# A change to a kernel

A Trainium2 kernel in raw Bass. Each change is traced through the code before it is run; then its result is given, and at the end why.

## The inputs

From the reference program:

~~~python
kernel_name = 'mk_adaln_d2_jaxref_r8_e8c1d2'
~~~

The reference program's inputs, by name, type and shape:

~~~text
L0_attn_x: float32 [8, 1024, 128]
L0_attn_W_in: float32 [128, 512]
L0_attn_conv_w: float32 [256, 1, 4]
L0_attn_conv_b: float32 [256]
L0_attn_W_x: float32 [256, 33]
L0_attn_W_dt: float32 [1, 256]
L0_attn_b_dt: float32 [256]
L0_attn_A_log: float32 [256, 16]
L0_attn_D_param: float32 [256]
L0_attn_W_out: float32 [256, 128]
L0_ffn_router_w: float32 [128, 8]
L0_ffn_w1: float32 [8, 128, 128]
L0_ffn_w2: float32 [8, 128, 128]
L0_ffn_shared_gate_up: float32 [128, 256]
L0_ffn_shared_down: float32 [128, 128]
L0_ffn_shared_gate_w: float32 [128, 1]
L0_c: float32 [8, 128]
L0_wmod: float32 [128, 768]
L1_attn_W_in: float32 [256, 128]
L1_attn_conv_w: float32 [128, 3]
L1_attn_W_x: float32 [96, 128]
L1_attn_W_dt: float32 [128, 64]
L1_attn_b_dt: float32 [128]
L1_attn_A_log: float32 [128, 16]
L1_attn_D_param: float32 [128]
L1_attn_W_C: float32 [128, 16]
L1_attn_W_out: float32 [128, 128]
L1_ffn_gate_w: float32 [8, 128]
L1_ffn_gate_b: float32 [8]
L1_ffn_expert_w: float32 [8, 128, 128]
L1_ffn_expert_b: float32 [8, 128]
L1_c: float32 [8, 128]
L1_wmod: float32 [128, 768]
~~~

## The kernel

This version passes the check below. Parts that the changes do not touch are left out, as marked.

~~~python
from contextlib import ExitStack
import concourse.bass as bass
from concourse import mybir
F32 = mybir.dt.float32
ALU = mybir.AluOpType
ACT = mybir.ActivationFunctionType
AX = mybir.AxisListType
P = 128
NB = 8
T = 1024
D = 128
DI = 256
NS = 16
# ... lines 14 to 20 left out
SHI = 4
SLO = NS // SHI
R = P // SLO
KPH = P // R
# ... lines 25 to 30 left out
S0 = KPH * H0 * NC * SHI
S1 = KPH * NC * SHI
KS0 = S0 // SHI
# ... lines 34 to 37 left out
def adaln_blocks(nc, x_in, w, rows0_dram, rows1_dram, comb0_dram, comb1_dram, gates_dram, out):
    with ExitStack() as ctx:
# ... lines 40 to 103 left out
        xs = sb("xs", [P, H0, T])
        zs = sb("zs", [P, H0, T])
        xs1 = sb("xs1", [P, T])
        zs1 = sb("zs1", [P, T])
        conv0_bc = zs[:, 0, :].rearrange("p (k d) -> p k d", k=TAPS0)
        conv1_bc = zs[:, 1, 0:TAPS1 * D].rearrange("p (k d) -> p k d", k=TAPS1)
        xdbl = sb("xdbl", [1 + 2 * NS, T])
# ... lines 111 to 113 left out
        dtx1 = sb("dtx1", [P, T])
# ... lines 115 to 152 left out
        mm = ps("mm", [P, MB, CH])
# ... lines 154 to 167 left out
        s_in_act = sem("s_in_act")
# ... lines 169 to 172 left out
        s_dtpre = sem("s_dtpre")
        s_pre = sem("s_pre")
# ... lines 175 to 188 left out
        s_carry = sem("s_carry")
        s_hc = sem("s_hc")
        s_hsum = sem("s_hsum")
        s_y1 = sem("s_y1")
        s_y2 = sem("s_y2")
        s_wg = sem("s_wg")
        s_out0 = sem("s_out0")
        s_xr0 = sem("s_xr0")
        s_cy = sem("s_cy")
        s_out1 = sem("s_out1")
        s_o1 = sem("s_o1")
        s_o1T = sem("s_o1T")
        s_xr2 = sem("s_xr2")
        s_lg = sem("s_lg")
        s_route = sem("s_route")
        s_ex = sem("s_ex")
        s_sg = sem("s_sg")
        s_combT = sem("s_combT")
        s_combT_act = sem("s_combT_act")
        s_crow = [sem(f"s_crow{i}") for i in range(3)]
        s_h1 = sem("s_h1")
        s_h1a = sem("s_h1a")
        s_sh = sem("s_sh")
        s_hw = sem("s_hw")
        s_hws = sem("s_hws")
        s_hwu = sem("s_hwu")
        s_hw1 = sem("s_hw1")
        s_ffn = sem("s_ffn")
        s_xr1 = sem("s_xr1")
        s_xo = sem("s_xo")
        s_store = [sem(f"s_store{c}") for c in range(NC)]
        N_CONST = 9 + NE + 1 + KPH + SLO + TAPS0 + TAPS1
        N_COPIED = 6
        N_MODS = N_COPIED + 4 + 4
        N_SETUP = N_MODS + 3 * 2 + 3 * 4
        IN0, SCAN0, ROUTE0, MOE0, IN1, SCAN1, TAIL1, MOE1 = \
            "in0", "scan0", "route0", "moe0", "in1", "scan1", "tail1", "moe1"
        LAG = {IN0: 0, SCAN0: 1, ROUTE0: 1, MOE0: 2, IN1: 2, SCAN1: 2, TAIL1: 3, MOE1: 3}
        STEPS = S0 + S1
        N_MOE1, N_IN0, N_IN1, N_MOE0 = range(4)
        NORM_MODS = {N_MOE0: (0, 3, ROUTE0), N_MOE1: (1, 3, MOE1), N_IN1: (1, 0, IN1), N_IN0: (0, 0, IN0)}
        IN_1 = {("xs", c): 2 * H0 + c for c in range(NC)} | {("zs", c): 2 * H0 + NC + c for c in range(NC)}
        IN_0 = {(what, c, m): c * (2 * H0 + 2 * NC) + H0 * k + m
                for c in range(NC) for k, what in enumerate(("xs", "zs")) for m in range(H0)}
        XDBL_1 = {c: 1 + c for c in range(NC)}
        XDBL_0 = {0: 0, 1: 1 + NC}
        DTPRE_1 = {c: H0 + c for c in range(NC)}
        DTPRE_0 = {(c, m): c * (H0 + NC) + m for c in range(NC) for m in range(H0)}
        N_ROUTE = (21, 19)
        ROUTE_FIRST = (N_ROUTE[1], 0)
        ROUTE_ORDER = (1, 0)
        EXP0 = NE + 1
        END1 = {NC - 1: 0} | {c: c + 1 for c in range(NC - 1)}
        Y0 = 1
        PLAN = []
        def plan(stage, engine, step, piece, *args):
            PLAN.append((step, stage, engine, piece, args))
        def plan_norm(stage, pos, steps, apart=0):
            plan(stage, "dve", steps[0], "stats", pos)
            plan(stage, "pool", steps[1], "rstd", pos)
            for c in range(NC):
                plan(stage, "act", steps[2], "norm", pos, c)
                plan(stage, "pe", steps[3] + apart * c, "xnT", pos, c)
                plan(stage, "act", steps[4] + apart * c, "hT", pos, c)
        def plan_router(stage, f, steps, apart=0):
            plan(stage, "pe", steps[0], "lg", f)
            plan(stage, "dve", steps[1], "route_max", f)
            plan(stage, "act", steps[2], "ex", f)
            plan(stage, "dve", steps[3], "route_first", f)
            plan(stage, "dve", steps[4], "route_second", f)
            for c in range(NC):
                plan(stage, "pe", steps[5] + apart * c, "combT", f, c)
                plan(stage, "act", steps[6] + apart * c, "combT", f, c)
                plan(stage, "sp", steps[6] + apart * c, "comb_store", f, c)
        def plan_end1(stage, c, steps):
            plan(stage, "dve", steps[0], "y_sum1", c)
            plan(stage, "pe", steps[1], "out1", c)
            plan(stage, "dve", steps[2], "gate1", c)
            plan(stage, "pe", steps[3], "out1_T", c)
            plan(stage, "dve", steps[4], "residual1", c)
# ... lines 269 to 275 stand in the diff
        plan(MOE1, "sp", 0, "gate_load", 2)
        plan(SCAN0, "pool", 4, "w_gate")
        def pair_step(k):
            return 4 * k + 2 * (k >= 3)
        for c in range(NC):
            for p in range((NE + 2) // 2):
                s = pair_step(c * (NE + 2) // 2 + p)
                for e in (2 * p, 2 * p + 1):
                    plan(MOE0, "pe", s, "h1", c, e)
                    if e < EXP0:
                        plan(MOE0, "act", s + 1, "silu_h", c, e)
                    if e < NE:
                        plan(MOE0, "dve", s + 3, "hw0", c, e)
                        plan(MOE0, "pe", s + 4, "second0", c, e)
                    if e < EXP0:
                        n = c * EXP0 + e - 3
                        cc, ee = n // EXP0, n % EXP0
                        r = 0 if n < 0 else pair_step(cc * (NE + 2) // 2 + ee // 2) + 3 + (ee == NE)
                        plan(MOE0, "sp", r, "comb_rep", c * EXP0 + e)
            plan(MOE0, "dve", s + 3, "shared", c)
            plan(MOE0, "pool", s + 4, "hws", c)
            plan(MOE0, "pe", s + 5, "second0", c, NE)
            plan(MOE0, "dve", s + 7, "scale", 0, c)
            plan(MOE0, "pool", s + 8, "moe_sum", 0, c)
            plan(SCAN0, "sp", s + 8, "load_again", c)
        plan_norm(MOE1, N_MOE1, (5, 7, 9, 12, 13))
        plan_router(MOE1, 1, (20, 21, 24, 26, 28, 40, 40), 1)
# ... lines 303 to 309 stand in the diff
        for c in range(NC):
            plan(IN1, "pe", 58, "xdbl1", c)
# ... lines 312 to 332 stand in the diff
                plan(IN0, "act", at_step["xs_act"], "silu0", "xs", c, m)
            for m in range(H0):
                plan(IN0, "pe", at_step["zs"], "in0", "zs", c, m)
                plan(IN0, "act", at_step["zs_act"], "silu0", "zs", c, m)
            plan(IN0, "pe", at_step["xdbl"], "xdbl0", c)
            plan(IN0, "act", at_step["xdbl"] + 1, "xdbl0", c)
            plan(IN0, "sp", at_step["xdbl"] + 1, "rows0", c)
            for m in range(H0):
                plan(IN0, "pe", at_step["dtpre"][m], "dtpre0", c, m)
                plan(IN0, "act", at_step["dtpre"][m] + 1, "relu_abs0", c, m)
            plan(IN0, "act", at_step["soft"], "soft0", c)
# ... lines 344 to 350 stand in the diff
            plan(MOE1, "pe", s + 1, "bias1", c)
            for e in range(NE):
                r = s + 1 + (5 * e) // 4
                plan(MOE1, "pool", r, "hw1", c, e)
                plan(MOE1, "pe", r + 1, "second1", c, e)
                plan(MOE1, "sp", r - 4 if c or e > 2 else s - 2, "comb_rep", NC * EXP0 + c * NE + e)
# ... lines 357 to 368 stand in the diff
        beside = {}
        for step, stage, engine, piece, args in sorted(PLAN, key=lambda p: p[0]):
            n = step + AHEAD[engine]
            n = min(max(n, -1), S0 - 1 if stage == IN1 else STEPS - 1)
            beside.setdefault((engine, n), []).append((stage, piece, args))
        def pieces(engine, n):
            return beside.get((engine, n), [])
        SIGNALS = {
            ("dve", "stats"): lambda pos: [(s_stats, 2)],
            ("dve", "route_max"): lambda f: [(s_route, 3)],
            ("dve", "route_first"): lambda f: [(s_route, 3 + 5)],
            ("dve", "route_second"): lambda f: [(s_route, N_ROUTE[f] - 11)],
            ("dve", "hw0"): lambda c, e: [(s_hw, 1)],
            ("dve", "shared"): lambda c: [(s_sh, 1)],
            ("dve", "scale"): lambda f, c: [(s_ffn, 1)],
            ("dve", "step0"): lambda c, m: [(s_dt, 1)],
            ("dve", "step1"): lambda c: [(s_dt, 1)],
            ("dve", "y_sum0"): lambda i: [(s_y1, 1)],
            ("dve", "y_sum1"): lambda c: [(s_cy, 1), (s_y1, 1)],
            ("dve", "residual0"): lambda c: [(s_xr0, 1)],
            ("dve", "gate1"): lambda c: [(s_o1, 1)],
            ("dve", "residual1"): lambda c: [(s_xr2, 1)],
            ("dve", SCAN0): lambda: [(s_u, S0), (s_scan, S0), (s_carry, S0 // SHI // NC)],
            ("dve", SCAN1): lambda: [(s_u, S1), (s_scan, S1), (s_carry, S1 // SHI // NC)],
            ("pool", "rstd"): lambda pos: [(s_rstd, 4)],
            ("pool", "w_gate"): lambda: [(s_wg, 1)],
            ("pool", "dtx0"): lambda c, m: [(s_dtx, 1)],
            ("pool", "dtx1"): lambda c: [(s_dtx, 1)],
            ("pool", "y_gated"): lambda i: [(s_y2, 1)],
            ("pool", "hw1"): lambda c, e: [(s_hw1, 1)],
            ("pool", "hws"): lambda c: [(s_hws, 1)],
            ("pool", "moe_sum"): lambda f, c: [(s_xo if f else s_xr1, 1)],
            ("pool", SCAN0): lambda: [(s_hc, S0)],
            ("pool", SCAN1): lambda: [],
            ("act", "norm"): lambda pos, c: [(s_xn, 1)],
            ("act", "hT"): lambda pos, c: [(s_hT, 1)],
            ("act", "silu0"): lambda what, c, m: [(s_in_act, 1)],
            ("act", "silu1"): lambda what, c: [(s_in_act, 1)],
            ("act", "xdbl0"): lambda c: [(s_xdbl_act, 1)],
            ("act", "xdbl1"): lambda c: [(s_xdbl_act, 1)],
            ("act", "cmat"): lambda c: [(s_cmat, 1)],
            ("act", "relu_abs0"): lambda c, m: [(s_pre, 2)],
            ("act", "relu_abs1"): lambda c: [(s_pre, 2)],
            ("act", "soft0"): lambda c: [(s_soft, 2)],
            ("act", "soft1"): lambda: [(s_soft, 2)],
            ("act", "ex"): lambda f: [(s_ex, 1)] + ([(s_sg, 1)] if f == 0 else []),
            ("act", "combT"): lambda f, c: [(s_combT_act, 1)],
            ("act", "silu_h"): lambda c, e: [(s_h1a, 1)],
            ("act", SCAN0): lambda: [(s_da, S0)],
            ("act", SCAN1): lambda: [(s_da, S1)],
            ("pe", "xnT"): lambda pos, c: [(s_xnT, 1)],
            ("pe", "in0"): lambda what, c, m: [(s_in, 1)],
            ("pe", "in1"): lambda what, c: [(s_in, 1)],
            ("pe", "xdbl0"): lambda c: [(s_xdbl, 1)],
            ("pe", "xdbl1"): lambda c: [(s_xdbl, 1)],
            ("pe", "cmat"): lambda c: [(s_cpe, 1)],
            ("pe", "dtpre0"): lambda c, m: [(s_dtpre, 1)],
            ("pe", "dtpre1"): lambda c: [(s_dtpre, 1)],
            ("pe", "lg"): lambda f: [(s_lg, 1)],
            ("pe", "combT"): lambda f, c: [(s_combT, 1)],
            ("pe", "h1"): lambda c, e: [(s_h1, 1)],
            ("pe", "second0"): lambda c, e: [(s_hwu, 1)],
            ("pe", "second1"): lambda c, e: [(s_hwu, 1)],
            ("pe", "bias1"): lambda c: [],
            ("pe", "out0"): lambda c: [(s_out0, 1)],
            ("pe", "out1"): lambda c: [(s_out1, 1)],
            ("pe", "out1_T"): lambda c: [(s_o1T, 1)],
            ("pe", SCAN0): lambda: [(s_dtxrep, S0 // SHI), (s_hsum, S0)],
            ("pe", SCAN1): lambda: [(s_dtxrep, S1 // SHI), (s_hsum, S1)],
            ("sp", "load_x"): lambda: [(s_x, 16)],
            ("sp", "load_again"): lambda c: [(s_again[c], 16)],
            ("sp", "rows0"): lambda c: [(s_rows0[c], 16)],
            ("sp", "rows1"): lambda: [(s_rows1, 16)],
            ("sp", "fill_b"): lambda lay, c: [(s_brep[lay][c], 16 * SLO)],
            ("sp", "fill_c"): lambda: [(s_crep, 16 * SLO)],
            ("sp", "comb_store"): lambda f, c: [(s_comb_row[f][c], 16)],
            ("sp", "comb_rep"): lambda n: [(s_crow[n % 3], 16)],
            ("sp", "gate_load"): lambda g: [(s_gate[g], 16)],
            ("sp", "store"): lambda c: [(s_store[c], 16)],
            ("sp", SCAN0): lambda: [(s_dtrep[i], S0 // SHI // 2 * SLO * 16) for i in range(2)],
            ("sp", SCAN1): lambda: [(s_dtrep[i], S1 // SHI // 2 * SLO * 16) for i in range(2)],
        }
        given = [SIGNALS[engine, piece](*args) for _, _, engine, piece, args in PLAN]
        given += [SIGNALS[engine, stage]() for engine in AHEAD for stage in (SCAN0, SCAN1)]
# ... lines 453 to 474 left out
        def bank_use(piece, args):
# ... lines 476 to 480 left out
            if piece in ("xdbl1", "xdbl0"):
                idx = (XDBL_1 if piece == "xdbl1" else XDBL_0)[args[0]]
                return ("xdbl", idx), s_xdbl_act, idx + 1
            if piece == "cmat":
                return ("cmat", args[0]), s_cmat, args[0] + 1
            if piece in ("dtpre1", "dtpre0"):
                idx = DTPRE_1[args[0]] if piece == "dtpre1" else DTPRE_0[args]
                return ("dtpre", idx), s_pre, 2 * (idx + 1)
# ... lines 489 to 517 left out
        bank = {}
        holder = [None] * MB
        order = [-1] * MB
        before = {}
        for n, (name, _, _) in enumerate(uses):
# ... lines 523 to 550 left out
        def _(sp_):
# ... lines 552 to 587 left out
            def fill_b(t, lay, c):
                cols = slice(CH * c, CH * c + CH)
                if lay:
                    wait_all((s_rows1, at(s_rows1, t, 16)), (s_u, at(s_u, t, S0 // NC * (c + 1))))
                    rep_rows(b_rep[:, c, :, :], rows1_dram, 0, s_brep[1][c], cols)
                elif c == 0:
                    wait_all((s_rows0[0], at(s_rows0[0], t, 16)), (s_u, at(s_u, t, S0 + S1 // NC)))
# ... lines 595 to 598 left out
            def fill_c(t):
                wait_all((s_rows0[0], at(s_rows0[0], t, 16)), (s_rows0[1], at(s_rows0[1], t, 16)),
                         (s_hc, at(s_hc, t, S0)))
                rep_rows(c_rep, rows0_dram, 1 + NS, s_crep, slice(0, T))
            def rows0(t, c):
# ... lines 604 to 606 left out
                sp_.dma_start(rows0_dram[:, cols], xdbl[:, cols]).then_inc(s_rows0[c], 16)
            def rows1(t):
                wait_all((s_xdbl_act, at(s_xdbl_act, t, XDBL_1[NC - 1] + 1)), (s_brep[1][0], at(s_brep[1][0], t, 0)),
                         (s_brep[1][1], at(s_brep[1][1], t, 0)))
                sp_.dma_start(rows1_dram, xdbl[0:NS, :]).then_inc(s_rows1, 16)
# ... lines 612 to 644 left out
            do = {"gate_load": gate_load, "fill_b": fill_b, "fill_c": fill_c, "rows0": rows0, "rows1": rows1, "comb_store": comb_store,
                  "comb_rep": comb_rep_row, "load_again": load_again, "load_x": load_x, "store": store}
            def one_pass(t, have):
                so_far = {}
                for n in range(-1, STEPS):
                    stage = SCAN0 if n < S0 else SCAN1
                    if n in (0, S0):
                        if stage not in have:
                            stand_in(sp_, t, so_far, "sp", stage, ())
                        add_up(so_far, "sp", stage, ())
                    if n >= 0 and n % SHI == 0 and stage in have:
                        rep_dt(t, n // SHI)
                    for of, piece, args in pieces("sp", n):
                        if of in have:
                            do[piece](t, *args)
                        else:
                            stand_in(sp_, t, so_far, "sp", piece, args)
                        add_up(so_far, "sp", piece, args)
# ... lines 663 to 666 left out
        def _(pool):
# ... lines 668 to 716 left out
            def dtx_0(t, c, m):
# ... lines 718 to 720 left out
                pool.wait_ge(s_in_act, at(s_in_act, t, IN_0["xs", c, m] + 1))
                pool.tensor_tensor(dtx[:, m, v], dt[:, m, v], xs[:, m, v], ALU.mult).then_inc(s_dtx, 1)
            def dtx_1(t, c):
                v = slice(CH * c, CH * c + CH)
                pool.wait_ge(s_dt, at(s_dt, t, c + 1))
                pool.wait_ge(s_in_act, at(s_in_act, t, IN_1["xs", c] + 1))
                pool.tensor_tensor(dtx1[:, v], dt1[:, v], xs1[:, v], ALU.mult).then_inc(s_dtx, 1)
            def y_gated(t, i):
# ... lines 729 to 732 left out
                pool.tensor_tensor(y2[:, m, :], y1[:], zs[:, m, CH * c:CH * c + CH], ALU.mult).then_inc(s_y2, 1)
# ... lines 734 to 753 left out
            do = {"w_gate": w_gate, "rstd": rstd_, "dtx0": dtx_0, "dtx1": dtx_1, "y_gated": y_gated, "hws": hws, "hw1": hw1,
                  "moe_sum": moe_sum}
            def one_pass(t, have):
# ... lines 757 to 761 left out
                for n in range(-1, STEPS):
                    if 0 <= n < S0 and SCAN0 in have:
# ... lines 764 to 777 left out
        def _(act):
# ... lines 779 to 784 left out
            def norm(t, pos, c):
                src = {N_MOE0: xr0, N_MOE1: xr2, N_IN1: xr1, N_IN0: xa}[pos]
# ... lines 787 to 792 left out
            def hT_(t, pos, c):
                lay, j, stage = NORM_MODS[pos]
                seq = seq_slice(t - LAG[stage])
                used, n = {N_MOE0: (s_in, IN_1["zs", NC - 1] + 1), N_MOE1: (s_hw1, 0), N_IN1: (s_h1, NC * (NE + 2)),
# ... lines 797 to 803 left out
                dst = {N_IN0: hTa, N_MOE1: hTb, N_IN1: hTc, N_MOE0: hTc}[pos]
                act.activation(dst[:, 3 + CH * c:3 + CH * c + CH], bank_of(("norm", pos, c)), ACT.Identity,
                               bias=mods[:, lay, j, seq], scale=mods[:, lay, j + 1, seq]).then_inc(s_hT, 1)
            def silu0(t, what, c, m):
# ... lines 808 to 810 left out
                if what == "xs":
# ... lines 812 to 814 left out
                dst = (xs if what == "xs" else zs)[:, m, CH * c:CH * c + CH]
                act.activation(dst, bank_of(("in", idx)), ACT.Silu, bias=conv_b0[:, m:m + 1] if what == "xs" else 0.0
                               ).then_inc(s_in_act, 1)
            def silu1(t, what, c):
                idx = IN_1[what, c]
                act.wait_ge(s_in, at(s_in, t, idx + 1))
                if what == "xs":
# ... lines 822 to 825 left out
                dst = (xs1 if what == "xs" else zs1)[:, CH * c:CH * c + CH]
                act.activation(dst, bank_of(("in", idx)), ACT.Silu).then_inc(s_in_act, 1)
            def xdbl_0(t, c):
                act.wait_ge(s_xdbl, at(s_xdbl, t, XDBL_0[c] + 1))
                act.wait_ge(s_rows1, at(s_rows1, t, 16 if c else 0))
                act.copy(xdbl[:, CH * c:CH * c + CH], bank_of(("xdbl", XDBL_0[c]))[0:1 + 2 * NS, :]).then_inc(s_xdbl_act, 1)
            def xdbl_1(t, c):
# ... lines 833 to 835 left out
                act.copy(xdbl[0:NS, CH * c:CH * c + CH], bank_of(("xdbl", XDBL_1[c]))[0:NS, :]).then_inc(s_xdbl_act, 1)
            def cmat(t, c):
                act.wait_ge(s_cpe, at(s_cpe, t, c + 1))
                act.wait_ge(s_cy, at(s_cy, t, 1))
                act.copy(c_mat[:, CH * c:CH * c + CH], bank_of(("cmat", c))).then_inc(s_cmat, 1)
            def relu_abs(t, i, relu_to, abs_to, bias):
                act.wait_ge(s_dtpre, at(s_dtpre, t, i + 1))
                v = bank_of(("dtpre", i))
# ... lines 844 to 851 left out
            def relu_abs1(t, c):
# ... lines 853 to 856 left out
                relu_abs(t, DTPRE_1[c], dtx1[:, v], dt1[:, v], b_dt1[:, 0:1])
            def soft(t, v, last, before):
# ... lines 859 to 862 left out
            def soft0(t, c):
                soft(t, dt[:, :, CH * c:CH * c + CH], DTPRE_0[c, H0 - 1], 2 + 2 * c)
            def soft1(t):
                soft(t, dt1[:], DTPRE_1[NC - 1], 0)
# ... lines 867 to 885 left out
            do = {"norm": norm, "hT": hT_, "silu0": silu0, "silu1": silu1, "xdbl0": xdbl_0, "xdbl1": xdbl_1,
                  "cmat": cmat, "relu_abs0": relu_abs0, "relu_abs1": relu_abs1, "soft0": soft0, "soft1": soft1, "ex": ex_,
                  "combT": combT_, "silu_h": silu_h}
            def one_pass(t, have):
                so_far = {}
                for n in range(-1, STEPS):
                    stage, neg_a = (SCAN0, neg_a0) if n < S0 else (SCAN1, neg_a1)
                    if n in (0, S0):
# ... lines 894 to 896 left out
                    if n >= 0 and stage in have:
                        kn = KPH if n >= S0 else H0 * KPH
                        j, i = n // SHI, n % SHI
                        k = (j - (KS0 if n >= S0 else 0)) % kn
# ... lines 901 to 913 left out
        def _(dve):
# ... lines 915 to 952 left out
            def stats_(t, pos):
                src = {N_MOE0: xr0, N_MOE1: xr2, N_IN1: xr1, N_IN0: xa}[pos]
                s_src, n_src = {N_MOE0: (s_xr0, NC), N_MOE1: (s_xr2, 1), N_IN1: (s_xr1, NC), N_IN0: (s_x, 16)}[pos]
# ... lines 956 to 972 left out
            def step1(t, c):
                v = slice(CH * c, CH * c + CH)
                dve.wait_ge(s_soft, at(s_soft, t, 2))
                dve.scalar_tensor_tensor(out=dt1[:, v], in0=dt1[:, v], scalar=EPS, in1=dtx1[:, v], op0=ALU.add,
# ... lines 977 to 996 left out
            def y_sum0(t, i):
# ... lines 998 to 1001 left out
                dve.scalar_tensor_tensor(out=y1[:], in0=xs[:, m, CH * c:CH * c + CH], scalar=d0[:, m:m + 1],
# ... lines 1003 to 1010 left out
            def y_sum1(t, c):
                tail, k = c == NC - 1, END1[c]
                dve.wait_ge(s_hsum, at(s_hsum, t, 0 if tail else S0 + HALF * (c + 1)))
# ... lines 1014 to 1020 left out
            def gate1(t, c):
# ... lines 1022 to 1025 left out
                dve.scalar_tensor_tensor(out=y2[:, 0, :], in0=bank_of(("out1", c)),
                                         scalar=mods[:, 1, 2, seq_slice(t - LAG[TAIL1 if tail else SCAN1])],
# ... lines 1028 to 1099 left out
            do = {"stats": stats_, "step0": step0, "step1": step1, "hw0": hw0, "shared": shared_,
# ... lines 1101 to 1103 left out
            def product(t, n):
                j, i = n // SHI, n % SHI
                c = (n - S0) // HALF if n >= S0 else n // (H0 * HALF)
                if i == 0:
                    dve.wait_ge(s_dtxrep, at(s_dtxrep, t, j + 1))
                    if n in (0, S0 // NC):
                        dve.wait_ge(s_brep[0][c], at(s_brep[0][c], t, 16 * SLO * c))
                    elif n in (S0, S0 + HALF):
# ... lines 1112 to 1114 left out
            def scan(t, n):
                lay1 = n >= S0
                c = (n - S0) // HALF if lay1 else n // (H0 * HALF)
# ... lines 1118 to 1121 left out
                dve.wait_ge(s_hc, at(s_hc, t, min(max(n - HR + 1, 0), S0)))
                dve.wait_ge(s_hsum, at(s_hsum, t, n - HR + 1 if lay1 else 0))
                first = 0 if n < S0 else S0
                if c == 0:
                    ends = (S0 // NC // SHI if lay1 else 0) + (n - first) // SHI
                else:
                    ends = S0 // NC // SHI + (HALF // SHI if lay1 else 0)
# ... lines 1129 to 1135 left out
            def one_pass(t, have):
# ... lines 1137 to 1139 left out
                for n in range(-1, STEPS):
                    stage = SCAN0 if n < S0 else SCAN1
                    if n in (0, S0):
# ... lines 1143 to 1147 left out
                    if n >= 0 and stage in have:
                        if n + 1 not in (S0, STEPS):
# ... lines 1150 to 1159 left out
        def _(pe):
# ... lines 1161 to 1169 left out
            for g, (lay, j) in enumerate(((0, 2), (0, 5), (1, 5))):
# ... lines 1171 to 1190 left out
            def in0(t, what, c, m):
                pe.wait_ge(s_hT, at(s_hT, t, NC * N_IN0 + NC))
                v = claim(pe, t, ("in", IN_0[what, c, m]))
                if what == "xs":
# ... lines 1195 to 1199 left out
            def in1(t, what, c):
                pe.wait_ge(s_hT, at(s_hT, t, NC * N_IN1 + NC))
                v = claim(pe, t, ("in", IN_1[what, c]))
                if what == "xs":
# ... lines 1204 to 1207 left out
            def xdbl_0(t, c):
                pe.wait_ge(s_in_act, at(s_in_act, t, IN_0["xs", c, H0 - 1] + 1))
                v = claim(pe, t, ("xdbl", XDBL_0[c]))
                for m in range(H0):
                    ins = pe.matmul(v[0:1 + 2 * NS, :], w_x0[:, m, :], xs[:, m, CH * c:CH * c + CH],
                                    start=(m == 0), stop=(m == H0 - 1))
                ins.then_inc(s_xdbl, 1)
            def xdbl_1(t, c):
                pe.wait_ge(s_in_act, at(s_in_act, t, IN_1["xs", c] + 1))
                v = claim(pe, t, ("xdbl", XDBL_1[c]))
                pe.matmul(v[0:NS, :], w_x1b[:], xs1[:, CH * c:CH * c + CH], start=True, stop=True).then_inc(s_xdbl, 1)
            def cmat(t, c):
                v = claim(pe, t, ("cmat", c))
                pe.matmul(v, w_cx1[:], xs1[:, CH * c:CH * c + CH], start=True, stop=True).then_inc(s_cpe, 1)
            def dtpre0(t, c, m):
                pe.wait_ge(s_xdbl_act, at(s_xdbl_act, t, XDBL_0[c] + 1))
                v = claim(pe, t, ("dtpre", DTPRE_0[c, m]))
                pe.matmul(v, w_dt0[0:1, P * m:P * m + P], xdbl[0:1, CH * c:CH * c + CH],
                          start=True, stop=True).then_inc(s_dtpre, 1)
            def dtpre1(t, c):
                pe.wait_ge(s_in_act, at(s_in_act, t, IN_1["xs", c] + 1))
                v = claim(pe, t, ("dtpre", DTPRE_1[c]))
                pe.matmul(v, w_dtx1[:], xs1[:, CH * c:CH * c + CH], start=True, stop=True).then_inc(s_dtpre, 1)
            def lg_(t, f):
                hT, wr, width = (hTb, gate_w1, NE) if f else (hTc, router, NE + 1)
                pe.wait_ge(s_hT, at(s_hT, t, NC * (N_MOE1 if f else N_MOE0) + NC))
# ... lines 1234 to 1290 left out
            do = {"xnT": xnT, "in0": in0, "in1": in1, "xdbl0": xdbl_0, "xdbl1": xdbl_1, "cmat": cmat, "dtpre0": dtpre0,
                  "dtpre1": dtpre1, "lg": lg_, "combT": combT_, "h1": h1_, "second0": second0, "bias1": bias1,
                  "second1": second1, "out0": out0, "out1": out1, "out1_T": out1_T}
            def replicate(t, j):
# ... lines 1295 to 1300 left out
                src = dtx1 if lay1 else dtx[:, m, :]
                pe.matmul(dtx_rep[:, j % 2, :], rep[:, k % KPH, :], src[:, CH * c:CH * c + CH],
                          start=True, stop=True).then_inc(s_dtxrep, 1)
            def state_sums(t, n):
                j, i = n // SHI, n % SHI
                kk, half = j % KPH, j // KPH
                if n < S0:
# ... lines 1308 to 1316 left out
            def one_pass(t, have):
# ... lines 1318 to 1321 left out
                for n in range(-1, STEPS):
                    stage = SCAN0 if n < S0 else SCAN1
                    if n in (0, S0):
# ... lines 1325 to 1406 left out
~~~

## The check

Each version is built for the chip and then run in the instruction-level simulator with its race detector on. The run must end, and the outputs must be finite and agree with the reference within bounds. A version can fail by a data race, a semaphore race, a deadlock, NaN or inf, wrong values, a read of memory that it has not written, or a refusal by the build. The simulator fills memory that was never written with NaN and refuses most reads of bytes that still belong to an earlier tile.

## Change 1, to the kernel above

~~~diff
--- before.py
+++ after.py
@@ -269,7 +269,7 @@
         plan_end1(TAIL1, NC - 1, (-1, 0, 1, 2, 3))
         for c in range(NC - 1):
             o = S0 + HALF * (c + 1)
-            plan_end1(SCAN1, c, (o + 2, o + 5, o + 7, o + 8, o + 10))
+            plan_end1(SCAN1, c, (o + 2, o + 5, o + 7, o + 9, o + 11))
         plan(SCAN0, "sp", 0, "gate_load", 0)
         plan(SCAN0, "sp", 0, "fill_b", 0, 1)
         plan(MOE0, "sp", 0, "gate_load", 1)
@@ -303,7 +303,7 @@
         plan_norm(IN1, N_IN1, (47, 48, 49, 50, 51), 1)
         for c in range(NC):
             plan(IN1, "pe", 53 + c, "in1", "xs", c)
-            plan(IN1, "act", 54 + c, "silu1", "xs", c)
+            plan(IN1, "act", 55, "silu1", "xs", c)
         for c in range(NC):
             plan(IN1, "pe", 56, "dtpre1", c)
             plan(IN1, "act", 57, "relu_abs1", c)
@@ -312,21 +312,21 @@
             plan(IN1, "act", 58, "xdbl1", c)
         plan(IN1, "act", 58, "soft1")
         for c in range(NC):
-            plan(IN1, "dve", 60, "step1", c)
-            plan(IN1, "pool", 61, "dtx1", c)
+            plan(IN1, "dve", 61, "step1", c)
+            plan(IN1, "pool", 62, "dtx1", c)
         for c in range(NC):
-            plan(IN1, "pe", 59, "in1", "zs", c)
-            plan(IN1, "act", 60, "silu1", "zs", c)
+            plan(SCAN1, "pe", 66, "in1", "zs", c)
+            plan(SCAN1, "act", 66, "silu1", "zs", c)
         for c in range(NC):
-            plan(IN1, "pe", 61, "cmat", c)
-            plan(IN1, "act", 61, "cmat", c)
+            plan(SCAN1, "pe", 68, "cmat", c)
+            plan(SCAN1, "act", 68, "cmat", c)
         plan(IN1, "sp", 55, "rows1")
         plan(IN1, "sp", 55, "fill_b", 1, 0)
         plan(SCAN1, "sp", S0, "fill_b", 1, 1)
         plan(IN0, "sp", 2, "load_x")
         plan_norm(IN0, N_IN0, (30, 31, 33, 42, 43))
-        IN0_STEPS = ({"xs": 45, "xs_act": 48, "zs": 49, "zs_act": 50, "xdbl": 51, "dtpre": (53, 55), "soft": 66},
-                     {"xs": 67, "xs_act": 72, "zs": 73, "zs_act": 74, "xdbl": 76, "dtpre": (78, 78), "soft": 79})
+        IN0_STEPS = ({"xs": 45, "xs_act": 48, "zs": 49, "zs_act": 50, "xdbl": 51, "dtpre": (53, 56), "soft": 71},
+                     {"xs": 70, "xs_act": 74, "zs": 75, "zs_act": 76, "xdbl": 79, "dtpre": (81, 81), "soft": 82})
         for c, at_step in enumerate(IN0_STEPS):
             for m in range(H0):
                 plan(IN0, "pe", at_step["xs"] + m, "in0", "xs", c, m)
@@ -344,7 +344,7 @@
             for m in range(H0):
                 plan(IN0, "dve", at_step["soft"] + 3 + m, "step0", c, m)
                 plan(IN0, "pool", at_step["soft"] + 4 + m, "dtx0", c, m)
-        plan(IN0, "sp", S0 + 14, "fill_c")
+        plan(IN0, "sp", S0 + 17, "fill_c")
         plan(IN0, "sp", S0 + HALF + 4, "fill_b", 0, 0)
         for c in range(NC):
             s = S0 + 12 * c
@@ -357,12 +357,12 @@
             plan(MOE1, "dve", s + 12, "scale", 1, c)
             plan(MOE1, "pool", s + 13, "moe_sum", 1, c)
             plan(MOE1, "sp", s + 13, "store", c)
-        plan_norm(ROUTE0, N_MOE0, (77, 78, 79, 82, 83))
-        plan_router(ROUTE0, 0, (84, 86, 87, 88, 89, 91, 92))
+        plan_norm(ROUTE0, N_MOE0, (79, 80, 81, 83, 84))
+        plan_router(ROUTE0, 0, (86, 87, 88, 89, 90, 92, 92))
         for i in range(NC * H0):
             plan(SCAN0, "dve", HALF * (i + 1) + 3, "y_sum0", i)
             plan(SCAN0, "pool", HALF * (i + 1) + 4, "y_gated", i)
-        for c, o in enumerate((44, 75)):
+        for c, o in enumerate((44, 77)):
             plan(SCAN0, "pe", o, "out0", c)
             plan(SCAN0, "dve", o + 1, "residual0", c)
         AHEAD = {"dve": 0, "act": DR - 1, "pool": -1, "pe": -2, "sp": 2 * SHI}
~~~

### Trace

1. Hunks in order.
 - `plan_end1(SCAN1, ...)`: `out1_T` and `residual1` for c=0 go one step later. Touches an `mm` bank, `s_o1T`, `s_xr2`.
 - IN1 `silu1 xs`: c=0 moves from 54 to 55. Touches `xs1`, `s_in_act`.
 - `step1` 60 to 61, `dtx1` 61 to 62: `dt1`, `dtx1`, `s_dt`, `s_dtx`.
 - `in1 zs` and `silu1 zs` go to SCAN1 at 66, `cmat` to SCAN1 at 68: `zs1`, `c_mat`, `mm` banks, `s_in`, `s_in_act`, `s_cpe`, `s_cmat`.
 - `IN0_STEPS`: half 0 `dtpre` (53, 55) to (53, 56), `soft` 66 to 71; half 1 is mostly three steps later, with `xs_act`, `zs` and `zs_act` two later.
 - `fill_c` S0+14 to S0+17: `c_rep`, `s_crep`.
 - ROUTE0 norm and router are shifted; `out0`/`residual0` c=1 move to 77/78.

2. Constants. SLO=4, R=32, KPH=4. The two halves of 512 columns give NC=2, and H0=2. So S0=64, S1=32, HALF=16, STEPS=96. Pieces are placed by `n = step + AHEAD[engine]`, with pe -2, pool -1, sp +8. The sort uses only `p[0]` and is stable, so a tie keeps PLAN order.

3. Input counters. `IN_0` c=0 takes 0..3, `IN_1` xs takes 4,5, zs takes 6,7, and `IN_0` c=1 takes 8..11. PE issue order: in0 c=0 at 45, 46, 49, 49; in1 xs at 53, 54; in1 zs at 66, 66; in0 c=1 at 70, 71, 75, 75. ACT: 48, 50, 55, 66, 74, 76. Both orders match the indices. Had half 1 of IN0 preceded the moved zs, `IN_1["zs", c]` would be wrong, but 66 < 70 and 66 < 74.

4. Does `in1 zs` at 66 read an overwritten `hTc`? The next writer is `hT_` for N_MOE0, at 84. Its entry is `N_MOE0: (s_in, IN_1["zs", NC - 1] + 1)`, a count of 8, reached by the second zs product. IN1 and SCAN1 both have LAG 2, so the move does not change the sequence index. That closes it.

5. Is `c_mat` late for a reader? `cmat` waits `s_cy` for 1, and `s_cy` is raised only by `y_sum1`, which marks that piece as the `c_mat` reader. The tail `y_sum1(1)` runs at -1 and `y_sum1(0)` at 64+16+2=82. ACT `cmat` is planned at 68, so the reader stays later. The reader's own wait lies in left-out lines. No printed scan wait needs `s_cmat`. `zs1` at 66 likewise precedes the end pieces at 82.

6. xdbl counters: `XDBL_0[0]`=0, `XDBL_1`=1,2, `XDBL_0[1]`=3. The planned steps are 51, 58, 58, 79, in index order. `rows1` waits 3 copies. `rows0(1)` is at sp 80+8=88 and `fill_c` at 81+8=89, so the wait for `s_rows0[1]` follows its own DMA. Before the change these were 85 and 86.

7. dtpre counters: `DTPRE_0` c=0 has 0,1, `DTPRE_1` has 2,3, and c=1 has 4,5. New tie at 56: `dtpre1` (IN1, earlier in PLAN) and `dtpre0(0,1)`. PE now issues idx 0, then 2, 3, 1. Real `s_dtpre` values: idx0→1, idx2→2, idx3→3, idx1→4. Does ACT read a bank too early? At 57 ACT has the same tie and the same order. `relu_abs1(0)` waits 3, its product being count 2. `relu_abs1(1)` waits 4, its product being 3. `relu_abs0(0,1)` waits 2 with its product at 4, but the same queue has already passed the wait for 4. All three reads are ordered.

8. Does that wait for 4 close a cycle? It needs `dtpre0(0,1)`, which needs `s_xdbl_act` 1 from step 52 and a bank claim. A cycle needs that bank to be one of those just taken by idx 2 or 3. The Trainium skill's PSUM page gives 8 banks per partition; `MB` and the picker are left out. With least-recent reuse and more than two or three banks, no cycle appears.

9. Release counts: idx 1 is released at `s_pre` 4, yet real values are idx0→2, idx2→4, idx3→6, idx1→8. A claim of idx 1's bank could pass after `relu_abs1(0)`, while `relu_abs0(0,1)` still reads. That would be a real race if this bank were claimed alone. idx 3's bank is released at 8, which is reached only when `relu_abs0(0,1)` is done. idx 3 is used just before idx 1, so rotation takes its bank first on the same PE queue, and the wait for 8 covers the next claim. `order = [-1] * MB` suggests such rotation, but the picker is left out. This stays open, with weight on safe.

10. Does `soft` read early? `soft1` at 58 uses `DTPRE_1[NC - 1]`, a count of 8, so it follows all four pairs. `soft0(0)` at 71 has last index 1, but sits behind `soft1` on ACT. Its data is complete.

11. WAR on `xdbl`: `dtpre0(0,1)` reads `xdbl[0:1, 0:512]`, and ACT `xdbl_1(0)` writes `xdbl[0:NS, 0:512]` at 58. Its extra waits are left out and may count `s_dtpre` to 2, now too low. ACT has already met `s_dtpre` 4 in `relu_abs1(1)`, which is exactly `dtpre0(0,1)` completing. Ordered.

12. soft and dt: `soft1` 58, `soft0` 71 and 82 keep the order behind `before` 0, 2, 4. `step1` 61 and `dtx1` 62 (pool n=61) lie before 63, and `step1` waits only `s_soft` 2. `step0` at 74, 75, 85, 86 and `dtx0` at 75, 76, 86, 87 fit below 95.

13. ROUTE0: `residual0(1)` 78, stats 79, rstd 80, norm 81, xnT 83, hT 84, lg 86, route_max 87, ex 88, first 89, second 90, combT 92. Every producer comes first. `out0(1)` at 77 follows `y_gated(3)` at 68. `gate1(0)` at 87 rewrites `y2` well after it, and out1_T 89 and residual1 91 follow in order.

14. Weighing. The printed counters keep their order except dtpre, where the tie reverses idx 1 against 2 and 3. Its readers are covered by the wait for 4 and the `soft1` wait for 8. The riskiest new access is the PE's reuse of `dtpre0(0,1)`'s bank, which rests on the neighbouring bank's release at `s_pre` 8. If the unseen picker departs from rotation, the first failure would be a data race, or else a cycle. The forecast is a pass, with that reservation.

Verdict before the run: it passes the check (chance of passing: 64 in 100).

### Result

The version failed with a data race.

~~~text
PsumBankConflict: PSUM bank conflict (core 0): Activation READ(mm) and the earlier PE WRITE(mm) both use PSUM bank 6, partitions 0-31, and nothing orders them: the earlier instruction is PE instruction #60 and engine Activation is only synchronized with PE instructions through #59.
Prior Instruction I-12440 :  PE Matmult wait:S[s_in_act]>=7 out=[dt.float32@mm_set+512:[[1536, 128], [1, 512]]] in=[dt.float32@xdbl_set:[[1024, 1], [1, 512]], dt.float32@w_dt0_set+128:[[256, 1], [1, 128]]] start_tensor_calc=True stop_tensor_calc=True tile_size=(32, 128) tile_position=(0, 0)  update:S[s_dtpre]++1
Current Instruction I-3991 : ACT Activation wait:S[s_dtpre]>=3 out=[dt.float32@dtx_set+1024:[[2048, 128], [1, 512]]] in=[dt.float32@mm_set+512:[[1536, 128], [1, 512]], dt.float32@b_dt0_set+1:[[2, 128], [1, 1]], 1, 0] func=ActivationFunctionType.Relu  update:S[s_pre]++1
~~~

## Trying a fix

Step 7 saw the reversal but trusted an ACT wait that need not exist. PE #60 is `dtpre0(0,1)` (`w_dt0` offset 128, `xdbl` offset 0); the Activation is `relu_abs0(0,1)` (`dtx` offset 1024). Its wait of 3 is one above the printed 2, so `at`, left out, likely adds one. Moving half 0's `dtpre` to (53, 56) puts this product after both `dtpre1` pieces, so their two increments satisfy a wait meant for index 1. In a pass without IN1, `of in have` selects `stand_in`; likely the counts still rise while ACT runs no `relu_abs1`, hence never waits for 4. The repair is to make issue order match `DTPRE_0` and `DTPRE_1`. Step 55 does so; renumbering would also alter release counts and perhaps left-out waits. The other printed counters keep their order.

~~~diff
--- before.py
+++ after.py
@@ -326,5 +326,5 @@
         plan(IN0, "sp", 2, "load_x")
         plan_norm(IN0, N_IN0, (30, 31, 33, 42, 43))
-        IN0_STEPS = ({"xs": 45, "xs_act": 48, "zs": 49, "zs_act": 50, "xdbl": 51, "dtpre": (53, 56), "soft": 71},
+        IN0_STEPS = ({"xs": 45, "xs_act": 48, "zs": 49, "zs_act": 50, "xdbl": 51, "dtpre": (53, 55), "soft": 71},
                      {"xs": 70, "xs_act": 74, "zs": 75, "zs_act": 76, "xdbl": 79, "dtpre": (81, 81), "soft": 82})
         for c, at_step in enumerate(IN0_STEPS):
~~~

PE then issues indices 0, 1, 2, 3 and ACT reads them at 54, 56, 57, 57, so waits and bank releases again count their own pieces, with stand-ins or without. With three `mm` banks, `dtpre0(0,1)` likely reuses the bank of `in1 xs` for c=0, whose `silu1` now sits at 55; its operand is issued earlier, so no cycle is seen. A second fault hidden in the moved SCAN1 pieces or half 1 remains possible but less likely. Chance of passing: 85 in 100.

The patched version passed the check.

The run confirms that step 55 for `dtpre0(0,1)` removes the race; the patched version was not run on a chip. This cures the fault: product 1 again raises the count that its reader waits for. It gives up the one-step delay of that product and keeps the rest of the change. The parts on `at`, `stand_in` and bank reuse were guesses at left-out lines, marked as likely. The choice by `of in have` is printed only for the `sp` queue; that PE and ACT choose in the same way is inferred too. No other printed place needs mending.

## Why change 1 failed

The deciding rule comes from the code: `act.wait_ge(s_dtpre, at(s_dtpre, t, i + 1))` names a count, not a product. The wait proves only that this many increments have come, so product `i` must be among them unless another wait on the same queue covers it; issue in index order ensures that. Before the change the steps 53, 55 and 56 gave that order in every pass, whatever stages it held. A chip is exposed too: by the Trainium skill's PSUM page, a PE write and a ScalarE read on one bank and quadrant at the same time can raise `PSUM_COLLISION` and give wrong data; a read too early gets old contents.

The trace in hindsight. Step 7 closed the early wait with "the same queue has already passed the wait for 4". That assumed IN1 runs in every pass containing IN0. `LAG` gives IN0 0 and IN1 2, so tracing the pass with t=0 would have exposed it. The lines that fill `have` are left out, but the report fits: an ACT queue that had passed the wait for 4 would be synchronized with PE instruction #60, and it was synchronized only through #59.

Step 11 rests on the same wait; where IN1 is absent its overwriting `xdbl_1` is absent too, so no separate fault follows there. Step 10's claim that `soft0(0)` sits behind `soft1` likewise holds only when IN1 is present. Step 14 repeats the error: it calls the readers covered by the waits for 4 and 8, and it names the reuse of the bank as the riskiest access, while the access that failed was the first read of `dtpre0(0,1)` itself.

Step 8 leaned on 8 PSUM banks, but the message's `mm` row of 1536 fp32 values is three 512-value banks, so its "more than two or three" margin was unsupported. Step 9's release inversion was left open as likely safe. The patched version puts idx 1 before 2 and 3, so it does not have that inversion.

To carry over. When a schedule move brings pieces that share a counted semaphore level with or past one another, check issue order against the index each wait uses. Where the pieces belong to different stages, repeat the check for passes where one stage is absent and replaced by stand-ins, since a protecting wait may vanish with it.
